# Ordering of the SP queue's setup stores of constant rows against the Pool engine's initial fills

A Trainium2 kernel in raw Bass, reviewed for correctness before it was run.

## The reference

~~~python
import numpy as np
import jax
import jax.numpy as jnp
def _softmax(x, axis=-1):
    return jax.nn.softmax(x, axis=axis)
def _gelu(x):
    return jax.nn.gelu(x, approximate=True)
def _silu(x):
    return jax.nn.silu(x)
def _sigmoid(x):
    return jax.nn.sigmoid(x)
def _layernorm(x, axis=-1, eps=1e-05):
    m = jnp.mean(x, axis=axis, keepdims=True)
    v = jnp.var(x, axis=axis, keepdims=True)
    return (x - m) / jnp.sqrt(v + eps)
def _scatter_add(tgt, idx, src, axis=0):
    return tgt.at[idx].add(src)
def _segment_sum(src, seg, n):
    return jax.ops.segment_sum(src, seg, n)
kernel_name = 'mk_prb_d1_jaxref_r8_d39e0a'
def setup_inputs(seed: int=0):
    np.random.seed(seed)
    _w = jnp.asarray
    def _L0_attn_setup():
        import jax, jax.numpy as jnp
        import numpy as np
        NUM_BUCKETS = 63
        def _rp_bucket(N):
            rel = jnp.arange(N)[None, :] - jnp.arange(N)[:, None]
            half = NUM_BUCKETS // 2
            return (jnp.clip(rel, -half, half) + half).astype(jnp.int32)
        key = jax.random.key(seed)
        ks = jax.random.split(key, 7)
        B, N, C, H = (4, 128, 128, 16)
        hd = C // H
        g = lambda k, shp, sc: jax.random.normal(k, shp, jnp.float32) * sc
        return {'x': g(ks[0], (B, N, C), 1.0), 'w_qkv': g(ks[1], (3 * C, C), C ** (-0.5)), 'w_proj': g(ks[2], (C, C), C ** (-0.5)), 'b_proj': jnp.zeros((C,), jnp.float32), 'rpe_q_table': g(ks[3], (H, hd, NUM_BUCKETS), 0.02), 'rpe_k_table': g(ks[4], (H, hd, NUM_BUCKETS), 0.02), 'rpe_v_table': g(ks[5], (H, NUM_BUCKETS, hd), 0.02)}
    _L0_attn_in = _L0_attn_setup()
    def _L0_ffn_setup():
        import jax, jax.numpy as jnp
        import numpy as np
        E = 64
        K = 6
        CAP = 64
        ROUTE_SCALE = 1.0
        key = jax.random.key(seed)
        ks = jax.random.split(key, 9)
        B, S, D, I = (2, 128, 128, 88)
        SI = 2 * I
        s = 0.02
        return {'x': jax.random.normal(ks[0], (B, S, D), jnp.float32), 'gate_w': jax.random.normal(ks[1], (E, D), jnp.float32) * s, 'gate_b': jnp.zeros((E,), jnp.float32), 'w1': jax.random.normal(ks[2], (E, I, D), jnp.float32) * s, 'w2': jax.random.normal(ks[3], (E, D, I), jnp.float32) * s, 'w3': jax.random.normal(ks[4], (E, I, D), jnp.float32) * s, 'ws1': jax.random.normal(ks[5], (SI, D), jnp.float32) * s, 'ws2': jax.random.normal(ks[6], (D, SI), jnp.float32) * s, 'ws3': jax.random.normal(ks[7], (SI, D), jnp.float32) * s}
    _L0_ffn_in = _L0_ffn_setup()
    _d = {'L0_attn_x': _L0_attn_in['x'], 'L0_attn_w_qkv': _L0_attn_in['w_qkv'], 'L0_attn_w_proj': _L0_attn_in['w_proj'], 'L0_attn_b_proj': _L0_attn_in['b_proj'], 'L0_attn_rpe_q_table': _L0_attn_in['rpe_q_table'], 'L0_attn_rpe_k_table': _L0_attn_in['rpe_k_table'], 'L0_attn_rpe_v_table': _L0_attn_in['rpe_v_table'], 'L0_ffn_gate_w': _L0_ffn_in['gate_w'], 'L0_ffn_gate_b': _L0_ffn_in['gate_b'], 'L0_ffn_w1': _L0_ffn_in['w1'], 'L0_ffn_w2': _L0_ffn_in['w2'], 'L0_ffn_w3': _L0_ffn_in['w3'], 'L0_ffn_ws1': _L0_ffn_in['ws1'], 'L0_ffn_ws2': _L0_ffn_in['ws2'], 'L0_ffn_ws3': _L0_ffn_in['ws3']}
    _x0 = _d['L0_attn_x']
    _d['L0_attn_x'] = jax.random.normal(jax.random.fold_in(jax.random.key(seed), 1), (4, 1024, 128), dtype=_x0.dtype)
    del _x0
    return _d
def reference(L0_attn_x, L0_attn_w_qkv, L0_attn_w_proj, L0_attn_b_proj, L0_attn_rpe_q_table, L0_attn_rpe_k_table, L0_attn_rpe_v_table, L0_ffn_gate_w, L0_ffn_gate_b, L0_ffn_w1, L0_ffn_w2, L0_ffn_w3, L0_ffn_ws1, L0_ffn_ws2, L0_ffn_ws3):
    def _L0_attn_ref(x, w_qkv, w_proj, b_proj, rpe_q_table, rpe_k_table, rpe_v_table):
        import jax, jax.numpy as jnp
        import numpy as np
        NUM_BUCKETS = 63
        def _rp_bucket(N):
            rel = jnp.arange(N)[None, :] - jnp.arange(N)[:, None]
            half = NUM_BUCKETS // 2
            return (jnp.clip(rel, -half, half) + half).astype(jnp.int32)
        B, N, C = x.shape
        H = rpe_k_table.shape[0]
        hd = C // H
        scale = hd ** (-0.5)
        qkv = (x @ w_qkv.T).reshape(B, N, 3, H, hd).transpose(2, 0, 3, 1, 4)
        q, k, v = (qkv[0] * scale, qkv[1], qkv[2])
        attn = jnp.einsum('bhid,bhjd->bhij', q, k)
        rp = _rp_bucket(N)
        idx = rp[None, None]
        qL = jnp.einsum('bhid,hdm->bhim', q, rpe_k_table)
        attn = attn + jnp.take_along_axis(qL, idx, axis=-1)
        kL = jnp.einsum('bhjd,hdm->bhjm', k * scale, rpe_q_table)
        attn = attn + jnp.swapaxes(jnp.take_along_axis(kL, idx, axis=-1), 2, 3)
        attn = jax.nn.softmax(attn, axis=-1)
        out = jnp.einsum('bhij,bhjd->bhid', attn, v)
        a_t = attn.transpose(2, 3, 0, 1)
        S = jax.vmap(lambda a, seg: jax.ops.segment_sum(a, seg, num_segments=NUM_BUCKETS))(a_t, rp)
        out = out + jnp.einsum('inbh,hnd->bhid', S, rpe_v_table)
        x_out = out.transpose(0, 2, 1, 3).reshape(B, N, C)
        return x_out @ w_proj.T + b_proj
    def _L0_ffn_ref(x, gate_w, gate_b, w1, w2, w3, ws1, ws2, ws3):
        import jax, jax.numpy as jnp
        import numpy as np
        E = 64
        K = 6
        CAP = 64
        ROUTE_SCALE = 1.0
        shape = x.shape
        D = shape[-1]
        xf = x.reshape(-1, D)
        T = xf.shape[0]
        scores = jax.nn.softmax(xf @ gate_w.T, axis=-1)
        _, idx = jax.lax.top_k(scores + gate_b, K)
        weights = jnp.take_along_axis(scores, idx, axis=1) * ROUTE_SCALE
        flat_e = idx.reshape(-1)
        order = jnp.argsort(flat_e)
        se = flat_e[order]
        counts = jnp.bincount(flat_e, length=E)
        starts = jnp.cumsum(counts) - counts
        pos = jnp.arange(T * K) - starts[se]
        tok = order // K
        xb = jnp.zeros((E, CAP, D), xf.dtype).at[se, pos].set(xf[tok], mode='drop')
        h = jax.nn.silu(jnp.einsum('ecd,eid->eci', xb, w1)) * jnp.einsum('ecd,eid->eci', xb, w3)
        yb = jnp.einsum('eci,edi->ecd', h, w2)
        valid = (pos < CAP).astype(xf.dtype)
        contrib = yb[se, jnp.minimum(pos, CAP - 1)]
        wf = weights.reshape(-1)[order] * valid
        y = jnp.zeros_like(xf).at[tok].add(contrib * wf[:, None])
        z = jax.nn.silu(xf @ ws1.T) * (xf @ ws3.T) @ ws2.T
        return (y + z).reshape(shape)
    x = L0_attn_x
    xn = _layernorm(x, axis=-1)
    x = x + _L0_attn_ref(xn, L0_attn_w_qkv, L0_attn_w_proj, L0_attn_b_proj, L0_attn_rpe_q_table, L0_attn_rpe_k_table, L0_attn_rpe_v_table) + _L0_ffn_ref(xn, L0_ffn_gate_w, L0_ffn_gate_b, L0_ffn_w1, L0_ffn_w2, L0_ffn_w3, L0_ffn_ws1, L0_ffn_ws2, L0_ffn_ws3)
    return x
_drawn_inputs = setup_inputs
def setup_inputs(seed=0):
    import zlib
    import numpy as np
    out = dict(_drawn_inputs(seed))
    spreads = {'L0_attn_b_proj': (0.0, 0.367), 'L0_ffn_gate_b': (0.0, 0.8)}
    factors = {'L0_attn_rpe_q_table': 39.96,
     'L0_attn_rpe_k_table': 64.0,
     'L0_attn_rpe_v_table': 16.493,
     'L0_ffn_gate_w': 8.0,
     'L0_ffn_w1': 8.0,
     'L0_ffn_w2': 8.0,
     'L0_ffn_w3': 8.0,
     'L0_ffn_ws1': 8.0,
     'L0_ffn_ws2': 8.0,
     'L0_ffn_ws3': 8.0}
    for name, (base, spread) in spreads.items():
        noise = np.random.default_rng([zlib.crc32(name.encode()), seed]).standard_normal(out[name].shape)
        drawn = base * np.exp(spread * noise) if base else spread * noise
        out[name] = jnp.asarray(drawn.astype(out[name].dtype))
    for name, factor in factors.items():
        out[name] = (out[name] * factor).astype(out[name].dtype)
    return out
~~~

## The kernel before

This version failed with a data race:

~~~text
RaceCondition: Single-core race (core 0)
READ(Q2) without proper synchronization with prior op WRITE(Q2) which is Pool instruction #9, but this READ is only synchronized with Pool instructions through #5. The current op is SDMA packets on HWDGE queue of SP (qSPDynamicHW) engines 0,1,2,3,4,5,6,7,8,9,10,11,12,13,14,15 (#33 on engine 0).
Prior Instruction I-2899 :  PL Memset out=[dt.bfloat16@Q2_set:[[2048, 71], [1, 2048]]] mode=Const constant=16256 
Current Instruction I-89 :  SP DMACopy wait:S[pads_set]>=2 out=[dt.bfloat16@q_img_set+196608:[[245760, 16], [4096, 3], [1, 2048]]] in=[dt.bfloat16@Q2_set:[[2048, 16], [0, 3], [1, 2048]]] queue=qSPDynamicHW mode=Copy oob_is_err=True cce_op=AluOpType.bypass single_packet=False ant_dge_precooked=True  update:S[ones_out]+=16
~~~

Parts that the change does not touch are left out, as marked.

~~~python
from contextlib import ExitStack
import concourse.bass as bass
from concourse import mybir
F32 = mybir.dt.float32
BF16 = mybir.dt.bfloat16
I32 = mybir.dt.int32
ALU = mybir.AluOpType
ACT = mybir.ActivationFunctionType
AX = mybir.AxisListType
P = 128
COMBOS = 6
K_PART = [0, 0, 1, 1, 0, 2]
Q_PART = [0, 1, 0, 1, 2, 0]
TILE = 32
WIN = 3 * TILE
SPAN = 6 * TILE
REACH = SPAN + P - 1
VARS = 2
DIST = 4 * TILE - 1
ROW_M = 8
ROW_S = 11
ROW_L = 65
ROW_K = 73
ROWS = 71
IMAGE = ROWS - ROW_S
LOW = DIST - 1
DROW = 1024 + 128
SLOTS = 16
LAG = 6
PAIR = 2
CHUNKS = 4
PITCH = 1024 + TILE
BIG = 1.0e30
# ... lines 34 to 48 left out
def program(nc, x, wqkvg, w_proj, b_proj, rk_far, rq_far, rk_dist, rq_dist, rv_rows, rv_far,
            gate_b, w13, w2, ws1, ws3, ws2, ident_c, tri_c, kconst_c, vmask_c, slot_c, out):
    B, N, C = x.shape
    T = B * N
    NB = T // P
    G = T // 512
    H = 16
    HD = C // H
    HEADS = B * H
    NJ = N // P
    E = gate_b.shape[1]
    I = w13.shape[3]
    QUADS = E // 4
    assert (T // 512) % 2 == 0 and QUADS % 2 == 0
    SC = float(HD) ** -0.5
    CAP = 64
    hm = 30
    LISTS = 25
    ctx = ExitStack()
    with ctx:
        def sb(name, shape, dt=F32):
            return ctx.enter_context(nc.sbuf_tensor(name, shape, dt))
        def sem(name):
            return ctx.enter_context(nc.semaphore(name))
        def dram(name, shape, dt=F32):
            return nc.dram_tensor(name, shape, dt, kind="Internal").ap()
# ... lines 75 to 83 left out
        X = sb("X", [P, NB, C])
        XNA = sb("XNA", [P, NB, C])
        VR = sb("VR", [P, B, NJ, H, HD])
        TV = sb("TV", [P, H, VARS, HD])
        PT = sb("PT", [P, TILE + NJ * N + TILE])
# ... lines 89 to 98 left out
        WT = sb("WT", [P, PAIR, 2 * N])
# ... lines 100 to 104 left out
        WP = sb("WP", [P, NJ, SPAN])
        TOE = sb("TOE", [P, SPAN, HD])
# ... lines 107 to 122 left out
        KT = sb("KT", [P, CAP + T // 8])
# ... lines 124 to 129 left out
        LG = LGt[:, :].rearrange("p (a e) -> p a e", e=E)
# ... lines 131 to 142 left out
        QB = NB // 4
# ... lines 144 to 149 left out
        KR, CR = WPf[:, 0:512], WPf[:, 512:N]
        QP0, fz = cut(PT, fz, [P, 3, 512], BF16)
        QP = [QP0]
        KP = [cut(TOEf, 0, [P, 3, 512], BF16)[0]]
        CP = [cut(TOEf, 768, [P, 3, 512], BF16)[0]]
        QP1, fz = cut(PT, fz, [P, 3, 512], BF16)
        KP1, fz = cut(PT, fz, [P, 3, 512], BF16)
        CP1, fz = cut(PT, fz, [P, 3, 512], BF16)
        QP.append(QP1)
        KP.append(KP1)
        CP.append(CP1)
        KF, fz = cut(PT, fz, [P, 512])
        EX, fz = cut(PT, fz, [P, 2, 512])
        Z, fz = cut(PT, fz, [P, 1024])
        XT, fz = cut(PT, fz, [P, 2, 512])
        QF, fz = cut(PT, fz, [P, 512])
        assert fz <= TILE + NJ * N
        WTf = WT[:, :, :].rearrange("p a b -> p (a b)")
        CT = WTf[:, 2 * N:3 * N].rearrange("p (a n) -> p a n", a=2)
        WTb = WTf.bitcast(BF16).rearrange("p (r s j n) -> p r s j n", r=PAIR, s=4, j=NJ)
        at = 0
        HG, at = cut(WTf, at, [P, 2, 512])
        wq_s, at = cut(WTf, at, [P, 3 * C + E])
        ws1_s, at = cut(WTf, at, [P, 2 * I])
        ws3_s, at = cut(WTf, at, [P, 2 * I])
        ws2_s, at = cut(WTf, at, [P, 2, C])
        bp_s, at = cut(WTf, at, [P, C])
        cqk, at = cut(WTf, at, [P, 2, 2 * H])
        st6, at = cut(WTf, at, [P, NB, 6])
        mean, at = cut(WTf, at, [P, NB])
        rstd, at = cut(WTf, at, [P, NB])
        tmpn, at = cut(WTf, at, [P, 2, NB])
        assert at <= 3072
        ygf = yg[:, :]
        at = 0
        gb_s, at = cut(ygf, at, [P, E])
        trib, at = cut(ygf, at, [P, P], BF16)
        rmax, at = cut(ygf, at, [P, NB])
        rsum, at = cut(ygf, at, [P, NB])
        top8, at = cut(ygf, at, [P, NB, 8])
        pcol, at = cut(ygf, at, [P, 1])
        assert at <= 6 * C
        rvr_s = WPf[0:DIST, N:N + C]
        rev_s = WPf[:, N + C:N + 2 * C]
        vm_s = WPf[0:2, N + 2 * C:N + 2 * C + 2 * P]
        rvf_s = ew[0:2, 0:C]
        tres = exb[:, :, 0:P]
        tprt, _ = cut(ew2[:, :], 0, [P, 3, 2, P], BF16)
        XNAf = XNA[:, :, :].rearrange("p a b -> p (a b)")
        LGf = LGt[:, :]
        W13, W2, XB = [], [], []
        for t13, t2, tx in ((ew, ew2, exb[:, :, :].rearrange("p a c -> p (a c)")),
                            (XNAf[:, 0:2048], XNAf[:, 704:2048], XNAf[:, 1216:2048]),
                            (XNAf[:, 2048:4096], XNAf[:, 2752:4096], XNAf[:, 3264:4096]),
                            (LGf, LGf[:, 704:2048], LGf[:, 1216:2048]),
                            (ygf, WPf[:, 0:4 * C], WPf[:, 4 * C:7 * C])):
            W13.append(t13[:, 0:8 * I].rearrange("p (m w i) -> p m w i", w=2, i=I))
            W2.append(t2[:, 0:4 * C].rearrange("p (m c) -> p m c", c=C))
            XB.append(tx[:, 0:2 * (C + E)].rearrange("p (a c) -> p a c", c=C + E))
        SETS = len(W13)
        assert 8 * I == 704
        XBT = [TOEf[:, 256 * p:256 * p + 256] for p in range(2)]
        EH = [TOEf[0:I, 512 + 256 * p:768 + 256 * p] for p in range(2)]
        EG = [dq_e[0:I, 256 * p:256 * p + 256] for p in range(2)]
        EY = [dq_s[:, 512 * p:512 * p + 256].rearrange("p (a n) -> p a n", n=P) for p in range(2)]
        Y = XNA
        PS = ctx.enter_context(nc.psum_tensor("PS", [P, 8, 512], F32))
        MISC = PS[:, 6:8, :].rearrange("p a b -> p (a b)")
        w_in, x_in, c_in, tabs_in = sem("w_in"), sem("x_in"), sem("c_in"), sem("tabs_in")
        zero_set, zeros_out, ones_out, acc_zeroed, zcol_set = (
            sem("zero_set"), sem("zeros_out"), sem("ones_out"), sem("acc_zeroed"), sem("zcol_set"))
        psum_zeroed, pads_set = sem("psum_zeroed"), sem("pads_set")
        dve_step, cut_step = sem("dve_step"), sem("cut_step")
        bn_done, max_step, rden_ready = sem("bn_done"), sem("max_step"), sem("rden_ready")
        stats_ready, rstd_ready = sem("stats_ready"), sem("rstd_ready")
        xn_ready, c_half = sem("xn_ready"), sem("c_half")
        xt_psum, xt_ready, qk_psum, qf_ready, kf_ready = (
            sem("xt_psum"), sem("xt_ready"), sem("qk_psum"), sem("qf_ready"), sem("kf_ready"))
        vg_psum, vg_copied = sem("vg_psum"), sem("vg_copied")
        sh_psum, sh_silu, sh_ready, z_psum, z_added = (
            sem("sh_psum"), sem("sh_silu"), sem("sh_ready"), sem("z_psum"), sem("z_added"))
        c_psum, cf_ready, cqk_scaled = sem("c_psum"), sem("cf_ready"), sem("cqk_scaled")
        q_cut, k_cut, c_cut, stacks_out = sem("q_cut"), sem("k_cut"), sem("c_cut"), [sem("stacks_out0"), sem("stacks_out1")]
        tv_psum, tv_ready, tabs_cut, tabs_out = (
            sem("tv_psum"), sem("tv_ready"), sem("tabs_cut"), sem("tabs_out"))
        route_max, route_exp, scores_ready, key_ready, key_psum, key_read, lists_ready, lists_psum, tok_read, tok_ready, pt_free = (
            sem("route_max"), sem("route_exp"), sem("scores_ready"), sem("key_ready"), sem("key_psum"), sem("key_read"),
            sem("lists_ready"), sem("lists_psum"), sem("tok_read"), sem("tok_ready"), sem("pt_free"))
        exb_zeroed = sem("exb_zeroed")
        list_of, halves_ready, halves_in = sem("list_of"), sem("halves_ready"), sem("halves_in")
        rows_out, y_in, acc_added, acc_in = sem("rows_out"), [sem(f"y_in{n}") for n in range(4)], sem("acc_added"), sem("acc_in")
        rows1_in, rows2_in, qd_in, ka_in = sem("rows1_in"), sem("rows2_in"), sem("qd_in"), sem("ka_in")
        wt_in = [sem(f"wt_in{q}") for q in range(CHUNKS)]
        s1_ready, s1_read, s2_ready, s2_read = (
            sem("s1_ready"), sem("s1_read"), sem("s2_ready"), sem("s2_read"))
        top_ready, top_psum, top_read, mparts_ready, mrow_in = (
            sem("top_ready"), sem("top_psum"), sem("top_read"), sem("mparts_ready"), sem("mrow_in"))
        dq_psum, dq_copied, dq_out, dq_in = sem("dq_psum"), sem("dq_copied"), sem("dq_out"), sem("dq_in")
        aj_psum, aj_high, aj_copied, aj_mid, aj_parts, aj_out = (
            sem("aj_psum"), sem("aj_high"), sem("aj_copied"), sem("aj_mid"), sem("aj_parts"), sem("aj_out"))
        win_in, toe_in, toe_out = [sem("win_in0"), sem("win_in1")], sem("toe_in"), sem("toe_out")
        y_psum, ym_ready = sem("y_psum"), sem("ym_ready")
        v_ready, pv_done, o_copied, fin_psum, on_ready = (
            sem("v_ready"), sem("pv_done"), sem("o_copied"), sem("fin_psum"), sem("on_ready"))
        ex_T, ex_Tc, ex_h, ex_silu, ex_g, ex_y, ex_yc, ex_out = (
            sem("ex_T"), sem("ex_Tc"), sem("ex_h"),
            sem("ex_silu"), sem("ex_g"), sem("ex_y"), sem("ex_yc"), [sem("ex_out0"), sem("ex_out1")])
        w13_in = [sem(f"w13_in{k}") for k in range(SETS)]
        w2_in = [sem(f"w2_in{k}") for k in range(SETS)]
        xb_in = [sem(f"xb_in{k}") for k in range(SETS)]
        rel_done = sem("rel_done")
        y_added = sem("y_added")
        pj_T, pj_Tc, pj_y, pj_add, stored = (
            sem("pj_T"), sem("pj_Tc"), sem("pj_y"), sem("pj_add"), sem("stored"))
        def live(h, c):
            return c is None or 0 <= h < HEADS
        def iterations(eng, body):
            for h in range(-4, hm):
                body(0, h, True)
            yield
            for h in range(hm, HEADS + 2):
                body(0, h, True)
        def routing(h):
            q, j = divmod(h + 3, 7)
            return (q, j) if 0 <= q < 4 else (None, None)
        def fresh(h):
            return h % 2 == 0 or h == hm - 1
        def after(g, count, n=1):
            return not isinstance(g, int) or g + n < count
        def projected(h, s):
            early = G // 2
            return {(HEADS, 10): range(0, early // 2), (HEADS + 1, 0): range(early // 2, early),
                    (None, None): range(early, G)}.get((h, s), ())
        def load_w13(eng, e):
            k = e % SETS
            eng.dma_start(W13[k].rearrange("p (j a) w i -> p j (a w i)", j=2),
                          w13.rearrange("p (j m) w i -> p j m (w i)", j=2)[:, :, 2 * e:2 * e + 2, :].rearrange("p j a n -> p j (a n)")
                          ).then_inc(w13_in[k], 16)
        def load_w2(eng, e):
            k = e % SETS
            eng.dma_start(W2[k][0:I, :, :].rearrange("p (j a) c -> p j (a c)", j=2),
                          w2.rearrange("i (j m) c -> i j m c", j=2)[:, :, 2 * e:2 * e + 2, :].rearrange("i j a c -> i j (a c)")
                          ).then_inc(w2_in[k], 16)
        def place(h):
            pair, r = divmod(h, 2 * H)
            return 2 * pair + r % 2, r // 2
        def rows(t, offset, pattern):
            return bass.AP(t.tensor, offset, pattern)
        ROWS_IN = 16 * 2
        TABLES = 16 * 3
        WINDOWS = 16
        AJ_OUT = 16 * 3
        STORES = 16 * (2 * COMBOS + 4)
        ZEROS = 16 * 4
        ACC_ZEROS = 16 * ((T + P) // (2 * (C + E)))
        ROWS_OUT = 16 * (G + 4)
        block = ctx.enter_context(nc.Block())
        @block.sync
        def _(sp):
            def parts_out(dst, src, part, sem_):
                for n in range(0, COMBOS, 2):
                    a, b = part[n], part[n + 1]
                    s = src[:, a:a + 1, :].ap
                    view = bass.AP(src.tensor, src[:, a:a + 1, :].offset,
                                   [list(s[0]), [(b - a) * src.ap[1][0], 2], list(s[-1])])
                    sp.dma_start(dst[:, n:n + 2, :], view).then_inc(sem_, 16)
            def rows_out_of(img, tok, src, part, sem_):
                for n in range(COMBOS):
                    sp.dma_start(img[:, 0:COMBOS * HD, tok].rearrange("h (d n) t -> h d n t", n=COMBOS)[:, :, n, :],
                                 src[:, part[n], :]).then_inc(sem_, 16)
            xv = x.rearrange("b (j p) c -> p (b j) c", p=P)
            for g in range(4):
                n = NB // 4
                sp.dma_start(X[:, n * g:n * g + n, :], xv[:, n * g:n * g + n, :]).then_inc(x_in, 16)
            for dst, src in ((tres[:, 0, :], rk_dist), (tres[:, 1, :], rq_dist), (ident[:, :], ident_c)):
                sp.dma_start(dst, src).then_inc(tabs_in, 16)
            for dst, src in ((wq_s, wqkvg), (ws1_s, ws1), (ws3_s, ws3), (wp[:, :], w_proj),
                             (cqk[:, 0, :], rk_far), (cqk[:, 1, :], rq_far)):
                sp.dma_start(dst, src).then_inc(w_in, 16)
            sp.dma_start(ws2_s[0:I], ws2.rearrange("c i d -> i c d")).then_inc(w_in, 16)
            sp.dma_start(rvr_s, rv_rows.rearrange("m h d -> m (h d)")).then_inc(w_in, 16)
            sp.dma_start(rev_s, rows(ident_c, 3, [[1, P], [1, P]])).then_inc(w_in, 16)
            sp.dma_start(bp_s, b_proj.partition_broadcast(P)).then_inc(w_in, 16)
            sp.dma_start(gb_s, gate_b.partition_broadcast(P)).then_inc(w_in, 16)
            sp.dma_start(vm_s, vmask_c[:, 0:2 * P]).then_inc(w_in, 16)
            sp.dma_start(rvf_s, rv_far).then_inc(w_in, 16)
            sp.wait_ge(tabs_cut, 1)
            parts_out(tab_stack[:, :, 0, :], tprt[:, :, 0, :], K_PART, tabs_out)
            parts_out(tab_stack[:, :, 1, :], tprt[:, :, 1, :], Q_PART, tabs_out)
            sp.wait_ge(zero_set, 1)
            sp.wait_ge(tv_ready, 1)
            edge = (REACH - DIST) // 2
            sp.dma_start(toe_d[:, 0:edge, :].rearrange("h m d -> h (m d)"), Z[0:H, 0:edge * HD]).then_inc(toe_out, 16)
            sp.dma_start(rows(toe_d, (edge + DIST) * HD, [[8 * HD, edge // 8], [REACH * HD, H], [1, 8 * HD]]),
                         dq_e[0:edge // 8, :].rearrange("p (h x) -> p h x", h=H)).then_inc(toe_out, 16)
            sp.dma_start(toe_d[:, edge:edge + DIST, :].rearrange("h m d -> m h d"),
                         Ym[0:DIST, 0:C].rearrange("p (h d) -> p h d", h=H)).then_inc(toe_out, 16)
            for k in range(2):
                sp.dma_start(dq_d[k, :, 0:64], Z[:, 0:64]).then_inc(zeros_out, 16)
                sp.dma_start(dq_d[k, :, 64 + N:DROW], Z[:, 0:DROW - 64 - N]).then_inc(zeros_out, 16)
            sp.wait_ge(pads_set, 2)
            for half in range(2):
                tok = slice(half * (T // 2), (half + 1) * (T // 2))
                ones = Q2[0:H, :, :].rearrange("p a n -> p (a n)").unsqueeze(1).broadcast_to([H, 3, 2 * N])
                for img, row in ((q_img, 48), (q_img, 57), (k_img, 51), (k_img, 54)):
                    sp.dma_start(img[:, row:row + 3, tok], ones).then_inc(ones_out, 16)
            def stores(g, p, k2):
                tok = bass.ds(g * 512, 512)
                sp.wait_ge(q_cut, g + 1)
                rows_out_of(q_img, tok, QP[p], Q_PART, stacks_out[p])
                sp.wait_ge(k_cut, g + 1)
                rows_out_of(k_img, tok, KP[p], K_PART, stacks_out[p])
                sp.wait_ge(c_cut, g + 1)
                for m in range(2):
                    sp.dma_start(q_img[:, 51 + 3 * m:54 + 3 * m, tok], CP[p][16 * m:16 * m + 16, :, :]).then_inc(stacks_out[p], 16)
                    sp.dma_start(k_img[:, 48 + 9 * m:51 + 9 * m, tok], CP[p][32 + 16 * m:48 + 16 * m, :, :]).then_inc(stacks_out[p], 16)
            for g in range(G):
                stores(g, g % 2, g // 2)
            sp.wait_ge(zeros_out, ZEROS)
            for p in range(2):
                sp.wait_ge(stacks_out[p], STORES * (G // 2))
            sp.wait_ge(tabs_out, 96)
            sp.wait_ge(toe_out, 48)
            sp.wait_ge(ones_out, 16 * 8)
            sp.wait_ge(psum_zeroed, 1)
            def load_rows(h, Qx, Kx, rows_in):
                (b, hh), r = place(h), h % PAIR
                tok = slice(b * N, b * N + N)
                sp.dma_start(Qx[ROW_S:ROWS, r, :], q_img[hh, :, tok]).then_inc(rows_in, 16)
                sp.dma_start(Kx[ROW_S:ROWS, r, :], k_img[hh, :, tok]).then_inc(rows_in, 16)
            def load_dq(h):
                b, hh = place(h)
                tok = slice(b * N, b * N + N)
                wait(sp, dq_psum, h)
                sp.dma_start(Qd[0:48, :], q_img[hh, 0:48, tok]).then_inc(qd_in, 16)
                if h % 2 == 0:
                    sp.dma_start(tabq[0:48, :], tab_stack[hh * HD:hh * HD + HD, :, 0, :].rearrange("d n p -> (d n) p")).then_inc(qd_in, 16)
            def load_aj(h):
                b, hh = place(h)
                tok = slice(b * N, b * N + N)
                wait(sp, aj_psum, 2 * h)
                sp.dma_start(Ka[0:48, :], k_img[hh, 0:48, tok]).then_inc(ka_in, 16)
                if h % 2 == 0:
                    sp.dma_start(tabk[0:48, :], tab_stack[hh * HD:hh * HD + HD, :, 1, :].rearrange("d n p -> (d n) p")).then_inc(ka_in, 16)
            def load_distances(h):
                sp.wait_ge(dq_out, 16 * (h + 1))
                wait(sp, aj_parts, 2 * h)
                sp.dma_start(dq_s[:, :], rows(dq_d, (h % 2) * P * DROW + 1, [[DROW + 1, P], [1, N]])).then_inc(dq_in, 16)
            def load_windows(t, q):
                if not 0 <= t < HEADS:
                    return
                sp.wait_ge(aj_out, AJ_OUT * (t + 1))
                wait(sp, s2_ready, SLOTS * (t - 2) + 4 * q + 4)
                if t == 1:
                    sp.wait_ge(s1_ready, 4 * q + 1)
                shear = rows(aj_d, (t % 3) * 4 * WIN * PITCH + TILE - 1 + 2 * P * q, [[PITCH - 1, WIN], [WIN * PITCH, 4], [1, 2 * P]])
                sp.dma_start(WTb[0:WIN, t % PAIR, :, 2 * q:2 * q + 2, :].rearrange("p s j n -> p s (j n)"), shear).then_inc(wt_in[q], 16)
            def load_results(n):
                sp.dma_start(Y[:, 8 * n:8 * n + 8, :], yb_d[n * 1024:(n + 1) * 1024, :].rearrange("(a p) c -> p a c", p=P)).then_inc(y_in[n], 16)
            def iteration(i, c, peeled):
                h = 4 * i + c
                on = lambda n: (not peeled) or 0 <= c + n < HEADS
                if on(-1) and fresh(h - 1):
                    wait(sp, y_psum, h - 1)
                    own = toe_d[bass.ds(place(h - 1)[1], 1), 0:SPAN, :].rearrange("a v d -> a (v d)")
                    sp.dma_start(TOE[:, :, :].rearrange("p a b -> p (a b)"),
                                 rows(own, own.offset, [[HD, P], [1, SPAN * HD]])).then_inc(toe_in, 16)
                if h == hm:
                    load_distances(h + 3)
                load_windows(h + 1, 2)
                if on(0):
                    sp.wait_ge(mparts_ready, h + 1)
                    for n in range(3):
                        sp.dma_start(Q2[ROW_M + n:ROW_M + n + 1, h % PAIR, :].rearrange("p (c j) -> p c j", j=TILE),
                                     mparts[:, n, :]).then_inc(mrow_in, 16)
                if on(2):
                    if h + 1 >= 0:
                        sp.wait_ge(s1_ready, SLOTS * (h + 1) + 1)
                    load_rows(h + 2, Q1, K1, rows1_in)
                if on(4):
                    sp.wait_ge(dq_copied, h + 5)
                    wait(sp, aj_psum, 2 * (h + 3))
                    sp.dma_start(dq_d[h % 2, :, 64:64 + N], dq_e[:, :]).then_inc(dq_out, 16)
                load_windows(h + 1, 3)
                if on(1):
                    if h >= 0:
                        sp.wait_ge(s2_ready, SLOTS * h + 1)
                    load_rows(h + 1, Q2, K2, rows2_in)
                if on(5):
                    load_dq(h + 5)
                if on(4) and h + 4 > 0:
                    load_aj(h + 4)
                load_windows(h + 2, 0)
                if h - hm in (3, 9, 15):
                    load_results((h - hm + 3) // 6)
                if 0 <= h < (T + P) // (2 * (C + E)):
                    n = 2 * (C + E)
                    sp.wait_ge(exb_zeroed, 1)
                    sp.dma_start(acc_d.rearrange("(p a) c -> p (a c)", p=P)[:, n * h:n * h + n],
                                 exb[:, :, :].rearrange("p a c -> p (a c)")).then_inc(acc_zeroed, 16)
                if 0 <= h < G:
                    sp.dma_start(xn_d[h * 512:(h + 1) * 512, 0:C].rearrange("(a p) c -> p a c", p=P),
                                 XNA[:, 4 * h:4 * h + 4, :]).then_inc(rows_out, 16)
                if 0 <= h + 2 < 28 and (h + 2) % 7 == 0:
                    q = (h + 2) // 7
                    sp.wait_ge(scores_ready, q + 1)
                    sp.dma_start(xn_d[q * QB * P:(q + 1) * QB * P, C:C + E].rearrange("(a p) e -> p a e", p=P),
                                 LG[:, QB * q:QB * q + QB, :]).then_inc(rows_out, 16)
                if on(3):
                    t = h + 3
                    sp.wait_ge(aj_parts, 2 * t + 2)
                    if t > 2:
                        sp.wait_ge(s1_ready, SLOTS * (t - 3) + 13)
                    for part in range(3):
                        sp.dma_start(rows(aj_d, (t % 3) * 4 * WIN * PITCH + part * TILE * (PITCH - 1), [[WIN * PITCH, 4], [PITCH, TILE], [1, N]]),
                                     ajp[:, part, :, :].rearrange("p j d -> p (j d)")).then_inc(aj_out, 16)
                if on(4) and h != hm - 1:
                    load_distances(h + 4)
                if h in (13, 16):
                    sp.wait_ge(rows_out, 16 * (G + 3))
                    load_w13(sp, {13: 1, 16: 2}[h])
                    load_w2(sp, {13: 1, 16: 2}[h])
                if h == 22:
                    sp.wait_ge(rows_out, ROWS_OUT)
                    sp.wait_ge(key_ready, 4)
                    load_w13(sp, 3)
                    load_w2(sp, 3)
                if h == 24:
                    sp.wait_ge(key_psum, 4)
                    load_w13(sp, 0)
                    load_w2(sp, 0)
                load_windows(h + 2, 1)
            load_dq(0)
            load_aj(0)
            steps = iterations(sp, iteration)
            next(steps)
            sp.wait_ge(y_psum, hm - 1)
            load_w13(sp, SETS - 1)
            load_w2(sp, SETS - 1)
            for e in range(QUADS):
                if e + SETS < QUADS:
                    sp.wait_ge(ex_h, e + 1)
                    load_w13(sp, e + SETS)
                    sp.wait_ge(ex_y, e + 1)
                    load_w2(sp, e + SETS)
                sp.wait_ge(ex_yc, e + 1)
                sp.dma_start(yb_d[e * 4 * CAP:(e + 1) * 4 * CAP, :].rearrange("(a p) c -> p a c", p=P), EY[e % 2]
                             ).then_inc(ex_out[e % 2], 16)
            for p in range(2):
                sp.wait_ge(ex_out[p], 16 * (QUADS // 2))
            load_results(0)
            for _ in steps:
                pass
            sp.wait_ge(dq_out, 16 * HEADS)
            ov = out.rearrange("b (j p) c -> p (b j) c", p=P)
            for g in range(G):
                sp.wait_ge(pj_add, g + 1)
                sp.dma_start(ov[:, g * 4:g * 4 + 4, :], X[:, g * 4:g * 4 + 4, :]).then_inc(stored, 16)
            sp.wait_ge(stored, 16 * G)
        @block.gpsimd
        def _(pool):
            pool.memset(Z, 0.0).then_inc(zero_set, 1)
            pool.dma_start(trib, tri_c).then_inc(c_in, 16)
            pool.memset(Ka[:, :], 0.0)
            pool.memset(Q1[:, :, :], 0.0)
            pool.memset(Q2[:, :, :], 1.0)
            pool.memset(Qd[:, :], 0.0)
            pool.memset(tabq[:, :], 0.0)
            pool.memset(tabk[:, :], 0.0)
            for J in range(2):
                pool.memset(Vst[:, J, :, :, :], 1.0)
            pool.memset(zcol[:, :], 0.0).then_inc(zcol_set, 1)
            pool.sem_inc(pads_set, 1)
            pool.wait_ge(zcol_set, 1)
            zero_row = zcol[:, :].broadcast_to([P, 512])
            pool.wait_ge(c_in, 16)
            def group(g, p, k2):
                def gstep(ins, k):
                    ins.then_inc(cut_step, 1)
                    pool.wait_ge(cut_step, g * 4 + k)
                pool.wait_ge(kf_ready, g + 1)
                gstep(pool.tensor_tensor(KR, KF, KP[p][:, 0, :], ALU.subtract), 1)
                gstep(pool.tensor_tensor(KP[p][:, 1, :], KR, zero_row, ALU.add), 2)
                gstep(pool.tensor_tensor(KR, KR, KP[p][:, 1, :], ALU.subtract), 3)
                pool.tensor_tensor(KP[p][:, 2, :], KR, zero_row, ALU.add).then_inc(k_cut, 1)
                pool.wait_ge(c_half, g + 1)
                gstep(pool.tensor_tensor(CR[0:64, :], CR[0:64, :], CP[p][0:64, 1, :], ALU.subtract), 4)
                pool.tensor_tensor(CP[p][0:64, 2, :], CR[0:64, :], zero_row[0:64, :], ALU.add).then_inc(c_cut, 1)
            for g in range(G):
                group(g, g % 2, g // 2)
            def dispatch(e):
                k = e % SETS
                for a in range(2):
                    n = 2 * e + a
                    pool.indirect_dma_start(
                        out=XB[k][:, a, :], out_offset=None, in_=xn_d,
                        in_offset=bass.IndirectOffsetOnAxis(ap=tok_i[:, 0, n:n + 1], axis=0),
                        bounds_check=T - 1, oob_is_err=False,
                    ).then_inc(xb_in[k], 16)
            def combine(n, half):
                pool.wait_ge(y_in[n // 8], 16)
# ... lines 551 to 608 left out
        def _(pe):
# ... lines 610 to 725 left out
            def values(h, J):
# ... lines 727 to 741 left out
                PTJ = PT[:, TILE + N * J:TILE + N * J + N].rearrange("p (t q x) -> p t q x", q=4, x=TILE)
# ... lines 743 to 784 left out
            def iteration(h, looped):
                on = lambda n: looped or 0 <= h + n < HEADS
                q_r, j_r = (None, None) if looped else routing(h)
                for s in range(SLOTS):
# ... lines 789 to 833 left out
                    if s == 8 and on(3):
# ... lines 835 to 841 left out
                        for part in range(2):
                            bank = 6 + part
                            for a in range(4):
                                J = 4 * part + a
# ... lines 846 to 848 left out
                            for a in range(4):
                                J = 4 * part + a
# ... lines 851 to 1084 left out
        def _(dve):
# ... lines 1086 to 1121 left out
            PER = 4
# ... lines 1123 to 1382 left out
def kernel(**inputs):
# ... lines 1384 to 1387 left out
    H, HD, NBK = a["attn_rpe_q_table"].shape
    C = H * HD
    E, D = a["ffn_gate_w"].shape
    I = a["ffn_w1"].shape[1]
# ... lines 1392 to 1439 left out
    for name, v in arrays.items():
        v = np.ascontiguousarray(v)
        feed[f"in_{name}"] = v
        args.append(nc.dram_tensor(f"in_{name}", v.shape, mybir.dt.from_np(v.dtype), kind="ExternalInput").ap())
    out = nc.dram_tensor("out_0", a["attn_x"].shape, F32, kind="ExternalOutput").ap()
# ... lines 1445 to 1448 left out
~~~

## The change

The kernel builds DRAM images of the stacked q and k operands, and some image rows are constant ones. SP copies those rows out of `Q2`, which Pool has filled with 1.0 during setup. The change makes SP wait on `zcol_set`, the semaphore carried by the last fill in Pool's sequence, as well as on `pads_set`. This orders the copies after the whole run of Pool fills.

~~~diff
--- before.py
+++ after.py
@@ -346,8 +346,9 @@
                          Ym[0:DIST, 0:C].rearrange("p (h d) -> p h d", h=H)).then_inc(toe_out, 16)
             for k in range(2):
                 sp.dma_start(dq_d[k, :, 0:64], Z[:, 0:64]).then_inc(zeros_out, 16)
                 sp.dma_start(dq_d[k, :, 64 + N:DROW], Z[:, 0:DROW - 64 - N]).then_inc(zeros_out, 16)
+            sp.wait_ge(zcol_set, 1)
             sp.wait_ge(pads_set, 2)
             for half in range(2):
                 tok = slice(half * (T // 2), (half + 1) * (T // 2))
                 ones = Q2[0:H, :, :].rearrange("p a n -> p (a n)").unsqueeze(1).broadcast_to([H, 3, 2 * N])
~~~

## The check

The check is the build for the chip, then a run in the instruction-level simulator with its race detector on. The run must end, and the outputs must be finite and agree with the reference within bounds. The ways it can end:

A. it passes
B. a data race: two accesses to the same memory (SBUF, PSUM or DRAM) that nothing orders, a PSUM bank conflict among them
C. a semaphore race: a wait that different increments can meet, or an increment or clear that is not ordered with a wait and can change what the wait sees
D. deadlock or hang: instructions wait on each other for ever, whether the build finds the cycle, the simulator stops, or the run times out
E. NaN or inf turns up in an output or on the way
F. wrong values: finite, but they differ from the reference by more than the check allows
G. a read of memory that was never written or still holds another tile's data, or an access out of bounds
H. the build refuses the kernel: no space, an operand or instruction that the hardware rules do not allow, or a check of the builder such as low-precision accumulation
I. the chip stops the program with an error

## The review, before the run

**The reported race.** `pool.memset(Q2[:, :, :], 1.0)` writes the source of the eight `ones` DMAs. SP previously waited on `pads_set` >= 2. Pool's share of that count comes from `pool.sem_inc(pads_set, 1)`, a sequencer operation that does not wait for the engine's fills. The Trainium skill's PSUM page says the same of an increment placed on a trailing sequencer instruction.

The tool's numbers agree. Counting back from `Q2` at #9 gives `Q1` #8, `Ka` #7, the `trib` DMA #6 and `Z` #5. SP knew Pool only through #5, which is the `zero_set` increment on the `Z` fill.

**What the new wait gives.** `pool.memset(zcol[:, :], 0.0).then_inc(zcol_set, 1)` is an engine-attached increment. After `Q2` come `Qd` #10, `tabq` #11, `tabk` #12, two `Vst` fills #13 and #14, and `zcol` #15. Waiting for it takes SP from #5 to #15, past #9. The detector's message gives SP's knowledge of these Pool instructions as one position ("through #5"), so completion of #15 covers the earlier fills. A wait that is its own SP instruction is credited, as `zero_set` already showed.

**Counts.** `zcol_set` has one visible increment, to 1. Pool and SP both wait for >= 1, and nothing shown clears it. `pads_set` >= 2 still needs Pool's increment and a second one from code not shown. No wait can be met by the wrong increment here.

**Deadlock.** Before `zcol`, Pool only issues fills and the `trib` DMA, and it waits on nothing. SP's new wait therefore cannot close a cycle.

**The DMAs.** `ones` is 16 partitions by 3 repeats (step 0) by 2048 bf16, and the destination is `[245760, 16], [4096, 3], [1, 2048]` with 60 × 4096 = 245760. The repeat is on the source only. The constant 16256 is 0x3F80, which is bf16 1.0. Ones rows are 48–50 and 57–59 of `q_img`, and 51–56 of `k_img`. `stores` writes rows 0–47 plus 51–56 of `q_img`, and rows 0–47 plus 48–50 and 57–59 of `k_img`. These are disjoint and cover all 60 rows.

**Reuse of `Q2`.** Later visible writers are `load_rows(h + 1, Q2, ...)` and the `mparts` rows. Both are SP DMAs issued after `sp.wait_ge(ones_out, 16 * 8)`, and 2 × 4 DMAs × 16 = 128 matches.

**Other setup counts.** `tabs_out` is 6 × 16 = 96, `toe_out` is 3 × 16 = 48, and `zeros_out` is 4 × 16 = 64. Each `stacks_out` gets 16 DMAs × 16 × 4 groups = 1024, which equals `STORES * (G // 2)`.

**Other buffers Pool fills.** `Ka`, `Q1`, `Qd`, `tabq` and `tabk` are next written by SP DMAs. These are issued after SP has seen `zcol_set`, and also after `k_cut` and `c_cut`, which are attached to later Pool work. PE should inherit that order through `rows1_in`, `qd_in` and `ka_in`.

**Least trusted place.** `pool.sem_inc(pads_set, 1)` remains as it was. Any hidden engine that touches a Pool-filled buffer with `pads_set` alone as its order would raise the same kind of race. `Vst` is the main candidate, because SP does not write it. However, `KF` is a single buffer that Pool reads in every group, so whoever refills it should have to wait for a Pool completion. That would carry the engine past the `Vst` fills long before the head loop. This is inference, since that code is not shown. The earlier run also stopped during setup, so nothing after this point is confirmed for this version.

**Numerics.** The change adds only a wait. The copied data and the arithmetic are unchanged.

Chances: A 0.68, B 0.15, C 0.02, D 0.03, E 0.02, F 0.06, G 0.02, H 0.01, I 0.01.

Forecast: A.

## The result

The version produced NaN or inf.

~~~text
NonfiniteError: aj_d has 5952 nan elements, 6.0546875%
~~~

## The repair

A later version passed the same check. Against the failing version:

~~~diff
--- before.py
+++ after.py
@@ -294,19 +294,19 @@
             pair, r = divmod(h, 2 * H)
             return 2 * pair + r % 2, r // 2
         def rows(t, offset, pattern):
             return bass.AP(t.tensor, offset, pattern)
         ROWS_IN = 16 * 2
         TABLES = 16 * 3
         WINDOWS = 16
         AJ_OUT = 16 * 3
         STORES = 16 * (2 * COMBOS + 4)
-        ZEROS = 16 * 4
+        ZEROS = 16 * (4 + 5)
         ACC_ZEROS = 16 * ((T + P) // (2 * (C + E)))
         ROWS_OUT = 16 * (G + 4)
         block = ctx.enter_context(nc.Block())
         @block.sync
         def _(sp):
             def parts_out(dst, src, part, sem_):
                 for n in range(0, COMBOS, 2):
                     a, b = part[n], part[n + 1]
                     s = src[:, a:a + 1, :].ap
@@ -341,18 +341,22 @@
             edge = (REACH - DIST) // 2
             sp.dma_start(toe_d[:, 0:edge, :].rearrange("h m d -> h (m d)"), Z[0:H, 0:edge * HD]).then_inc(toe_out, 16)
             sp.dma_start(rows(toe_d, (edge + DIST) * HD, [[8 * HD, edge // 8], [REACH * HD, H], [1, 8 * HD]]),
                          dq_e[0:edge // 8, :].rearrange("p (h x) -> p h x", h=H)).then_inc(toe_out, 16)
             sp.dma_start(toe_d[:, edge:edge + DIST, :].rearrange("h m d -> m h d"),
                          Ym[0:DIST, 0:C].rearrange("p (h d) -> p h d", h=H)).then_inc(toe_out, 16)
             for k in range(2):
                 sp.dma_start(dq_d[k, :, 0:64], Z[:, 0:64]).then_inc(zeros_out, 16)
                 sp.dma_start(dq_d[k, :, 64 + N:DROW], Z[:, 0:DROW - 64 - N]).then_inc(zeros_out, 16)
+            each = 3 * 4 * WIN * PITCH // P
+            for at in range(0, each, 2 * N):
+                n = min(2 * N, each - at)
+                sp.dma_start(rows(aj_d, at, [[each, P], [1, n]]), Z[:, :].bitcast(BF16)[:, 0:n]).then_inc(zeros_out, 16)
             sp.wait_ge(zcol_set, 1)
             sp.wait_ge(pads_set, 2)
             for half in range(2):
                 tok = slice(half * (T // 2), (half + 1) * (T // 2))
                 ones = Q2[0:H, :, :].rearrange("p a n -> p (a n)").unsqueeze(1).broadcast_to([H, 3, 2 * N])
                 for img, row in ((q_img, 48), (q_img, 57), (k_img, 51), (k_img, 54)):
                     sp.dma_start(img[:, row:row + 3, tok], ones).then_inc(ones_out, 16)
             def stores(g, p, k2):
                 tok = bass.ds(g * 512, 512)
~~~

## Which parts matter

Each of these was run through the same check:

- only the part of the repair at lines 303 to 303 (from `ZEROS = 16 * 4`) of the failing version: deadlocked ("DeadlockException: Deadlock detected! / simulate(): machine quiescent with 30 timeline(s) still parked — deadlock: /   core 0 I-11365: parked on SemWait { wait: SyncWait { sync_type: semaphore, id: 183, ant_name: Some("dq_psum"), wait_mode: sem_ge_imm, wait_value: Some(1), wait_reg: None }, receive_overhead_ns: 8 }")
- only the part of the repair at lines 350 to 350 (from `sp.wait_ge(zcol_set, 1)`) of the failing version: passed the check

## Why

**The unwritten bytes.** `aj_d` holds rows with a pitch of `PITCH = 1024 + TILE` = 1056 elements. The only printed writer is the `aj_out` store in `if on(3):`, with pattern `[[WIN * PITCH, 4], [PITCH, TILE], [1, N]]`. It writes N = 1024 elements per row. Within a part of 32 rows, the 32 elements after each row but the last are never written. The next part starts `TILE * (PITCH - 1)` = 33760 elements later, directly after the last row, which ends at 31 × 1056 + 1023 = 33759.

**The read.** `load_windows` reads 256 elements per row, starting at `TILE - 1 + 2 * P * q` and stepping `PITCH - 1` per row. In row r of a part, its columns run from 31 + 256q − r to 286 + 256q − r.

For q = 2 the last column is at most 798, so q = 0, 1 and 2 stay inside the written row. For q = 3 the last column is 1054 − r, while the store ends at column 1023. That leaves 31 − r unwritten elements in row r.

**The message.** Summed over r = 0..31, that is 496 per part. Three parts and four slots give 496 × 3 × 4 = 5952. The DMA reads 96 × 4 × 256 = 98304 elements, and 5952 / 98304 is 6.0546875%. Both numbers match the message exactly, so the failing access is a q = 3 window load.

The first such load in code order is `load_windows(h + 1, 3)` at h = −1, for t = 0. The message names no trip, and every t has the same gap. The wait on `aj_out` was no help, because the stores it counts never touch these bytes.

**Relation to the change.** The new `zcol_set` wait did not create the gap. The earlier version stopped at the race in setup, before any window load. This run got past that race and reached the gap.

**The repair.** The part at line 350 is the added loop. It computes `each` = 3 × 4 × 96 × 1056 / 128 = 9504 and issues five DMAs of bf16 zeros over all three regions of `aj_d`. Alone, it passed the check. Later `aj_out` stores leave the gaps alone, so the zeros stay. This cures the read of undefined bytes, and outputs with zeros there agree with the reference.

The line `ZEROS = 16 * (4 + 5)` only keeps the count in step with nine DMAs. Alone it deadlocked. SP parks at `sp.wait_ge(zeros_out, ZEROS)` needing 144, while four DMAs bring 64. That wait precedes `load_dq(0)` in SP's code, so `Qd` is never loaded. The timeline parked on `dq_psum` >= 1 lies downstream by inference; its line is not printed.

With the loop alone, the wait asks for 64 of the 144 that nine DMAs bring. The pass is probably explained by the `stacks_out` DMAs of earlier groups: two sets of buffers serve eight groups, so `q_cut` for the last group should follow their completion, and SP waits for it in `stores` before it reaches the wait for 64. Those DMAs are issued later on the same queue over all 16 engines. The Trainium skill's DMA page says each engine's increment lands only after that engine's earlier writes. This explanation was not tested.

**Not settled.** How the q = 3 columns are consumed is in code not printed, so it is unknown whether the gap values reach a result that matters. Zeroing only the gaps was not run.

## On a chip

On a chip the q = 3 load would fetch whatever bytes the DRAM held in the gaps, and they would land in `WTb`. Stale bytes could be NaN or large numbers, but whether that harms the output depends on consumer code not printed. This rests on the access patterns in the code; no chip run is shown.

## The review in hindsight

The review judged the race correctly: the new wait covers the `Q2` fill, and the next run got past it. The sentence "The change adds only a wait. The copied data and the arithmetic are unchanged." is also true of the change. The forecast failed because putting 0.68 on a pass assumed that code behind the first stop was sound, although the review itself had noted that "nothing after this point is confirmed for this version". NaN got only 0.02.

`aj_d` was never examined. The patterns of its store and of its window load are printed, as are `TILE`, `WIN`, `PITCH` and N. Comparing the store's last column, 1023, with the q = 3 load's last column, 1054 − r, would have shown, before any run, a gap that no printed line fills.

There was also a hint in a line the review did count. It found `zeros_out` = 4 × 16, and those four DMAs zero the two side pads of `dq_d`, which is also read with a sheared step. No printed line did the same for `aj_d`.

## What to carry to other kernels

When a change removes the first failure, the code behind it may be running for the first time, so it needs the same tracing as the changed lines. For a buffer written with one pitch and read with a sheared step, compute the first and last column of each read and compare them with the columns written, at the last chunk above all. When fills are added under a semaphore, move the fills and the wait count together: raising the count alone deadlocked here.
